# A change to a kernel

A Trainium2 kernel in raw Bass. Each change is traced through the code before it is run; then its result is given, and at the end why.

## The inputs

From the reference program:

~~~python
kernel_name = 'mk_sandwich_d2_jaxref_r8_8a5b8b'
~~~

The reference program's inputs, by name, type and shape:

~~~text
L0_attn_x: float32 [2, 512, 512]
L0_attn_Win: float32 [64, 512]
L0_attn_bin: float32 [64]
L0_attn_ln1_w: float32 [4, 64]
L0_attn_ln1_b: float32 [4, 64]
L0_attn_phz_re: float32 [4, 64]
L0_attn_phz_im: float32 [4, 64]
L0_attn_lc_re: float32 [4, 64]
L0_attn_lc_im: float32 [4, 64]
L0_attn_sc_lin: float32 [4, 64]
L0_attn_ln2_w: float32 [4, 64]
L0_attn_ln2_b: float32 [4, 64]
L0_attn_W1: float32 [4, 256, 64]
L0_attn_b1: float32 [4, 256]
L0_attn_W2: float32 [4, 64, 256]
L0_attn_b2: float32 [4, 64]
L0_attn_lnl_w: float32 [64]
L0_attn_lnl_b: float32 [64]
L0_attn_Wout: float32 [512, 64]
L0_attn_bout: float32 [512]
L0_ffn_packed_weight: int32 [512, 256]
L0_ffn_block_scales: float32 [512, 32]
L0_ffn_global_scale: float32 [1]
L0_ffn_lora_A: float32 [16, 512]
L0_ffn_lora_B: float32 [512, 16]
L1_attn_in_proj_w: float32 [512, 2048]
L1_attn_conv_w: float32 [1024, 4]
L1_attn_conv_b: float32 [1024]
L1_attn_x_proj_w: float32 [64, 1024]
L1_attn_dt_proj_w: float32 [1024, 32]
L1_attn_dt_bias: float32 [1024]
L1_attn_A_log: float32 [1024, 16]
L1_attn_D_param: float32 [1024]
L1_attn_out_proj_w: float32 [512, 1024]
L1_attn_dt_ln_w: float32 [32]
L1_attn_B_ln_w: float32 [16]
L1_attn_C_ln_w: float32 [16]
L1_ffn_w1: float32 [1792, 512]
L1_ffn_w1_scale: float32 [14, 4]
L1_ffn_w3: float32 [1792, 512]
L1_ffn_w3_scale: float32 [14, 4]
L1_ffn_w2: float32 [512, 1792]
L1_ffn_w2_scale: float32 [4, 14]
~~~

## The kernel

This version passes the check below. Parts that the changes do not touch are left out, as marked.

~~~python
from contextlib import ExitStack
import concourse.bass as bass
from concourse import mybir
F32 = mybir.dt.float32
I32 = mybir.dt.int32
ALU = mybir.AluOpType
ACT = mybir.ActivationFunctionType
AX_X = mybir.AxisListType.X
P = 128
W = 512
TOK = 1024
SEQ = 512
CH = 256
NCHUNK = TOK // CH
TB = CH // P
KT = W // P
DEPTH, DIM, DFF = 4, 64, 256
DIN, NS, RK = 1024, 16, 32
# ... lines 19 to 24 left out
DRING = 4
BRING = 3
FINE, COARSE = 32, 16
# ... lines 28 to 75 left out
    31: ["P.g11"],
}
def pieces(k, u):
    for name in AT[u]:
        who, what = name.split(".")
# ... lines 81 to 86 stand in the diff
    name = what.rstrip("0123456789")
    return name, int(what[len(name):] or 0)
SEGS = [(0, RK), (RK, RK + NS), (RK + NS, RK + 2 * NS)]
ROUNDS = range(-1, NCHUNK + 2)
def build(nc, a, out):
    ctx = ExitStack()
    with ctx:
        def sb(name, shape, dt=F32):
            return ctx.enter_context(nc.sbuf_tensor(name, shape, dt))
        def sem(name):
            return ctx.enter_context(nc.semaphore(name))
        PS = ctx.enter_context(nc.psum_tensor("PS", [P, 8, 512], F32))
        TR = (0, 1)
        MMB = (2, 3)
        GUB = (4, 5)
        YAB = (6, 7)
# ... lines 103 to 107 left out
        XR = sb("XR", [P, TOK // P, W])
        HT = sb("HT", [P, 2, KT, CH])
        XF = sb("XF", [P, KT, CH])
        LR = sb("LR", [P, TB, W])
        LP = sb("LP", [P, TB, W])
        weff = sb("weff", [P, 4, W])
        diagD = sb("diagD", [P, CT, P])
        ring = sb("ring", [P, SLOTS, 2048])
        DT = sb("DT", [P, 2, CT, CH])
        DTX = sb("DTX", [P, 2, CT, CH])
        XI = sb("XI", [P, CT, CH + 4])
        XC = sb("XC", [P, CT, CH])
        TH = sb("TH", [P, 2, CH])
        Y = sb("Y", [P, 2, TB, DIN])
        BB = sb("BB", [P, 2, 2, CH])
        DA = sb("DA", [P, DRING, HCT, CH])
        DBX = sb("DBX", [P, BRING, HCT, CH])
        H = sb("H", [P, 2, HCT, CH])
        HC = sb("HC", [P, UNITS, HCT])
        G = sb("G", [P, 2, W])
        GT = sb("GT", [P, 2, CH])
        HJ = sb("HJ", [P, 2, CH])
        SP = sb("SP", [P, TB, 64])
        SPN = sb("SPN", [P, 2, TB, 64])
        DR = sb("DR", [48, CH])
        HN = sb("HN", [P, SEQ])
        BS = sb("BS", [P, 8, TB, 6])
        MV = sb("MV", [P, 8, TB, 2])
        VE = sb("VE", [P, 8, TB])
        RS = sb("RS", [P, 8, TB])
# ... lines 138 to 140 left out
        NA = sb("NA", [P, P])
        scb = sb("scb", [P, 12 * NJ])
        cv = sb("cv", [P, CT, 3])
        XN0 = DTX[:, :, :, :].rearrange("p a c t -> p (a c t)").rearrange("p (n w) -> p n w", w=W)
        XT0 = DT[:, :, :, :].rearrange("p b (k e) t -> p b k (e t)", k=KT)
        COS = Y[:, 0, :, :].rearrange("p a (b t) -> p (a b) t", t=SEQ)
        SIN = Y[:, 1, :, :].rearrange("p a (b t) -> p (a b) t", t=SEQ)
        wk = DA[:, :, :, :].rearrange("p a c t -> p (a c t)").rearrange("p (n t) -> p n t", t=SEQ)
        wk2 = DBX[:, :, :, :].rearrange("p a c t -> p (a c t)").rearrange("p (n t) -> p n t", t=SEQ)
        hid = XC[:, :, :].rearrange("p c t -> p (c t)").rearrange("p (n t) -> p n t", t=SEQ)
        hth = H[:, :, :, :].rearrange("p a c t -> p (a c t)").rearrange("p (n t) -> p n t", t=SEQ)
        Hs, SQ, RSTD, Z, S, MR, MI = (wk[:, i, :] for i in range(7))
        T0 = wk[:, 7, :]
        UR, VI, HB = (wk2[:, i, :] for i in range(3))
        xi4 = XI[:, :, :].rearrange("p c t -> p (c t)")
        codes = LR[:, :, :].rearrange("p a t -> p (a t)").bitcast(I32).rearrange("p (h o) -> p h o", h=2)
        fieldf = LP[:, :, :].rearrange("p a t -> p (a t)").rearrange("p (h o) -> p h o", h=2)
        packed = XF[:, :, :].rearrange("p k t -> p (k t)").bitcast(I32).rearrange("p (h o) -> p h o", h=2)
        bsc = HT[:, 1, :, :].rearrange("p k t -> p (k t)").rearrange("p (h o) -> p h o", h=2)
        dtmp = wk2[:, 3:5, :]
        gsb = sb("gsb", [P, 1])
        FR = sb("FR", [P, DEPTH, FINE + 1])
        FI = sb("FI", [P, DEPTH, FINE + 1])
        CR = sb("CR", [P, DEPTH, COARSE + 1])
# ... lines 165 to 171 stand in the diff
        ident, cen_m, avg_m = C("ident"), C("cen"), C("avg")
        w1_at = BB[:, :, :, :].rearrange("p a b t -> p (a b t)")
        w2_at = G[:, 0, :]
        win_at = G[:, 1, 0:KT * DIM]
        winT = win_at.rearrange("p (k d) -> p k d", k=KT)
        w1T = w1_at.rearrange("p (l f) -> p l f", l=DEPTH)
        w2T = w2_at.rearrange("p (l f d) -> p l f d", l=DEPTH, f=2)
        woutT = wp[:, WP["wout"][0]:WP["wout"][1]]
        xpT = wp[:, WP["xp"][0]:WP["xp"][1]].rearrange("p (c e) -> p c e", c=CT)
        la_at = GT[0:16, :, :].rearrange("r a t -> r (a t)")
        loraA = la_at.rearrange("r (k i) -> r k i", k=4)
        loraB = HJ[0:16, :, :].rearrange("r a t -> r (a t)")
        dpT = lw[0:RK, :]
# ... lines 185 to 195 stand in the diff
            ffn0_prod ffn0_copied r3_stats r3_rstd x2n turned_x2 ht r2_stats r2_rstd r4_stats r4_rstd
            in_prod in_copied carry tail_kept conv conv_tanh xc
            xp_prod sp ms ms_rstd spn turned_bc dr b_stored
            dt_prod dt_split dt_log dt_ready dtx
            skip_prod skip_copied
            bb0 bb1 dbx decay states state_kept turned_h y_sum
# ... lines 202 to 206 left out
        readers = [("xt0_copied", i + 1) for i in range(8)]
# ... lines 208 to 239 left out
        def bank(name, value):
            return PS[:, MMB[mm_index[(name, value)] % 2], :]
        stream, last_use = [], {}
        for k in ROUNDS:
            for n in range(UNITS):
                for what, c in pieces(k, n):
# ... lines 246 to 249 left out
                    for it in uses:
                        if it not in last_use:
                            stream.append(it)
                        last_use[it] = (k, n)
        item = {it: q for q, it in enumerate(stream)}
# ... lines 255 to 257 left out
        def freed(kind, c, i):
            q = item[(kind, c, i)]
            return s[f"free{q % SLOTS}"], q // SLOTS + 1
        def in_done(c, m):
            return freed("ip", c, m // 2) if m % 2 else (s["in_prod"], 2 * c + m // 2 + 1)
        def z_done(c, i):
# ... lines 264 to 277 stand in the diff
            for g in range(2):
                sp.dma_start(bsc[:, g, :], a["bs"][16 * g:16 * g + 16, None, :].to_broadcast((16, 8, W))
                             ).then_inc(s["deq_in"], 16)
            sp.dma_start(gsb[:, :], a["gs"][None, :].to_broadcast((P, 1))).then_inc(s["deq_in"], 16)
            for dst, n in ((lw[:, :], "lw"), (la_at, "la"), (loraB, "lb")):
                sp.dma_start(dst, a[n]).then_inc(s["deq_in"], 16)
            sp.dma_start(scb[:, :], a["sc"][None, :].to_broadcast((P, 12 * NJ))).then_inc(s["misc_in"], 16)
            sp.dma_start(boutb[:, :], a["bout"][None, :].to_broadcast((P, W))).then_inc(s["misc_in"], 16)
            sp.dma_start(rmsb[:, :], a["rms"][None, :].to_broadcast((P, 64))).then_inc(s["misc_in"], 16)
            for j in range(NJ + 1):
                if j < NJ:
                    if j >= SLOTS:
                        sp.wait_ge(s[f"st{j % SLOTS}"], 16 * (j // SLOTS))
                    sp.dma_start(ring[:, j % SLOTS, 0:1536], a["wq"][j]).then_inc(s[f"pw{j % SLOTS}"], 16)
                if j >= 1:
                    sp.wait_ge(s["scaled"], j)
                    sp.dma_start(wsc[j - 1], ring[:, (j - 1) % SLOTS, 0:1536]).then_inc(s[f"st{(j - 1) % SLOTS}"], 16)
            for i in range(SLOTS):
                sp.wait_ge(s[f"st{i}"], 16 * len(range(i, NJ, SLOTS)))
            def fetch(q):
                kind, c, i = stream[q]
                if q >= SLOTS:
                    sp.wait_ge(*freed(*stream[q - SLOTS]))
# ... lines 301 to 304 left out
                sp.dma_start(dst, src).then_inc(s[f"ld{q % SLOTS}"], 16)
            def spread_b(c, m):
                g = 8 * c + m
                if m == 0:
                    sp.wait_ge(s["b_stored"], 16 * (c + 1))
                if g >= 2:
                    sp.wait_ge(s["dbx"], 4 * (g - 1))
# ... lines 312 to 317 left out
            for k in ROUNDS:
                for u in range(UNITS):
                    if 0 <= k < NCHUNK and u % 4 == 0 and u // 4 + 2 < NS // 2:
                        spread_b(k, u // 4 + 2)
                    for what, c in pieces(k, u):
                        if what == "turn_bc":
                            sp.wait_ge(s["dr"], c + 1)
                            sp.dma_start(b_rows[c], DR[RK:RK + NS, :]).then_inc(s["b_stored"], 16)
# ... lines 326 to 336 left out
                    for what, c in pieces(k, u):
                        if what == "result":
                            sp.wait_ge(s["result"], TB * (c + 1))
                            sp.dma_start(out.rearrange("(n p) v -> p n v", p=P)[:, TB * c:TB * c + TB, :],
                                         XR[:, TB * c:TB * c + TB, :]).then_inc(s["stored_out"], 16)
# ... lines 342 to 344 left out
            sp.wait_ge(s["stored_out"], 16 * NCHUNK)
        @block.tensor
        def _(pe):
            def turn(dst, src, srcs=4):
                for i in range(srcs):
                    last = pe.transpose(dst[:, i * P:(i + 1) * P], src(i), ident)
                return last
            def free(name, value):
                i = mm_index[(name, value)]
# ... lines 354 to 399 stand in the diff
                    if g >= 1:
                        pe.wait_ge(s["y_sum"], 2 * (g - 1) + tb + 1)
                    turn(PS[:, TR[tb], :], lambda i: H[:, g % 2, i, tb * P:(tb + 1) * P]
                         ).then_inc(s["turned_h"], 1)
            for k in ROUNDS:
                for u in range(UNITS):
                    if 0 <= k < NCHUNK:
                        scan_turn(UNITS * k + u)
                    for what, c in pieces(k, u):
# ... lines 409 to 414 stand in the diff
                                pe.matmul(bank("a_read", TB * c + tb + 1), HN[64 * b:64 * b + 64, t0:t0 + P],
                                          woutT[64 * b:64 * b + 64, :], start=True, stop=True
                                          ).then_inc(s["attn_out"], 1)
                        elif what == "turn_xn":
                            for tb in range(TB):
                                pe.wait_ge(s["xn"], TB * c + tb + 1)
                                free("xt", TB * c + tb + 1)
                                turn(bank("xt", TB * c + tb + 1),
                                     lambda e: LR[:, tb, 256 * (e // 2) + e % 2:256 * (e // 2) + 256:2]
                                     ).then_inc(s["turned_xn"], 1)
                        elif name == "ffn":
                            pe.wait_ge(s["weff_ready"], 4)
                            pe.wait_ge(s["xt"], TB * c + i + 1)
                            free("ffn0_copied", TB * c + i + 1)
                            for e in range(4):
                                last = pe.matmul(bank("ffn0_copied", TB * c + i + 1),
                                                 HT[:, c % 2, e, i * P:(i + 1) * P], weff[:, e, :],
                                                 start=e == 0, stop=e == 3)
                            last.then_inc(s["ffn0_prod"], 1)
# ... lines 434 to 439 left out
                        elif name == "in":
# ... lines 441 to 447 left out
                            for e in range(2):
                                o = ((2 * i + e) % HCT) * P
                                for kk in range(KT):
                                    last = pe.matmul(dst[:, e * CH:(e + 1) * CH], wi[:, kk, o:o + P],
                                                     HT[:, c % 2, kk, :], start=kk == 0, stop=kk == KT - 1)
                            last.then_inc(in_done(c, i)[0], 1)
                        elif what == "x_proj":
# ... lines 455 to 457 left out
                            for tb in range(TB):
                                for e in range(CT):
                                    last = pe.matmul(dst[:, 64 * tb:64 * tb + 64], XC[:, e, tb * P:(tb + 1) * P],
                                                     xpT[:, e, :], start=e == 0, stop=e == CT - 1)
                            last.then_inc(s["xp_prod"], 1)
                        elif what == "turn_bc":
# ... lines 464 to 466 left out
                            for tb in range(TB):
                                last = pe.transpose(dst[0:48, tb * P:(tb + 1) * P], SPN[:, c % 2, tb, 0:48], ident)
                            last.then_inc(s["turned_bc"], 1)
                        elif what in ("dt0", "dt1"):
                            pe.wait_ge(s["dr"], c + 1)
                            for m in (2 * i, 2 * i + 1):
                                free("dt_split", 4 * c + m + 1)
                                dst = bank("dt_split", 4 * c + m + 1)
                                for e in range(2):
                                    o = (2 * m + e) * P
                                    last = pe.matmul(dst[:, e * CH:(e + 1) * CH], dpT[:, o:o + P], DR[0:RK, :],
                                                     start=True, stop=True)
                                last.then_inc(s["dt_prod"], 1)
                        elif name == "skip":
                            pe.wait_ge(s["diag_ready"], 1)
                            for h in range(2):
                                r = 4 * c + 2 * i + h + 1
                                free("skip_copied", r)
                                for e in range(HCT):
                                    last = pe.matmul(bank("skip_copied", r)[:, e * P:(e + 1) * P],
# ... lines 487 to 489 left out
                        elif name == "z":
# ... lines 491 to 495 left out
                            for kk in range(KT):
                                last = pe.matmul(bank("z_read", 4 * c + i + 1), HT[:, c % 2, kk, tb * P:(tb + 1) * P],
# ... lines 498 to 506 left out
                        elif name == "out":
# ... lines 508 to 514 left out
                            for e in range(HCT):
                                last = pe.matmul(bank("out_copied", TB * c + tb + 1),
# ... lines 517 to 520 left out
                            elif h == 1:
                                last.then_inc(s["out_prod"], 1)
# ... lines 523 to 528 left out
                        elif name == "g":
# ... lines 530 to 535 left out
                            for e in range(2):
                                for kk in range(KT):
                                    last = pe.matmul(PS[:, GUB[g % 2], e * CH:(e + 1) * CH],
                                                     ring[:, slot, (e * KT + kk) * P:(e * KT + kk + 1) * P],
                                                     XF[:, kk, :], start=kk == 0, stop=kk == KT - 1)
                            last.then_inc(s["gu_prod"], 1)
                        elif name == "w":
# ... lines 543 to 547 left out
                            for tb in range(TB):
                                last = pe.matmul(PS[:, YAB[tb], :], HJ[:, g % 2, tb * P:(tb + 1) * P],
                                                 ring[:, slot, 1024:1536], start=i == 0, stop=i == NJ - 1)
                            last.then_inc(freed("w", c, i)[0], 1)
        @block.scalar
        def _(act):
            step = [0]
            def link(ins):
# ... lines 556 to 561 stand in the diff
            act.wait_ge(s["unit"], 1)
            link(act.activation(pz[:, 1, :], pz[:, 0, :], ACT.Ln))
# ... lines 564 to 590 stand in the diff
                if u == 0:
                    act.wait_ge(s["dt_ready"], k + 1)
                    if k == 0:
                        act.wait_ge(s["na_exp"], 1)
                if g >= DRING:
                    act.wait_ge(s["states"], g - DRING + 1)
                for i in range(HCT):
                    ct = HCT * h + i
                    last = act.activation(DA[:, g % DRING, i, :], DT[:, k % 2, ct, :], ACT.Exp,
                                          scale=NA[:, ct * NS + n:ct * NS + n + 1])
                last.then_inc(s["decay"], 1)
            for k in ROUNDS:
                for u in range(UNITS):
# ... lines 604 to 609 left out
                    for what, c in pieces(k, u):
                        name, i = parts(what)
                        if what == "turn_xn":
                            for tb in range(TB):
# ... lines 614 to 616 left out
                                if c == 1 and tb == 0:
                                    act.wait_ge(s["weff_ready"], 4)
                                act.activation(HT[:, c % 2, :, tb * P:(tb + 1) * P],
                                               bank("xt", TB * c + tb + 1).rearrange("p (k t) -> p k t", k=KT),
                                               ACT.Copy).then_inc(s["xt"], 1)
# ... lines 622 to 654 left out
                        elif what in ("dt0", "dt1"):
# ... lines 656 to 659 left out
                            for m in (2 * i, 2 * i + 1):
                                act.wait_ge(s["dt_prod"], 4 * c + m + 1)
                                src = bank("dt_split", 4 * c + m + 1)
                                for e in range(2):
# ... lines 664 to 666 left out
                                    last = act.activation(DT[:, c % 2, ct, :], src[:, e * CH:(e + 1) * CH],
# ... lines 668 to 700 left out
                        elif name == "out" and i % 2:
# ... lines 702 to 705 left out
                            if c == 0 and tb == 0:
                                act.wait_ge(s["weff_ready"], 4)
                            act.activation(LP[:, tb, :], bank("out_copied", TB * c + tb + 1), ACT.Copy
                                           ).then_inc(s["out_copied"], 1)
                        elif what == "turn_x3":
                            for tb in range(TB):
# ... lines 712 to 714 left out
                                act.activation(XF[:, :, tb * P:(tb + 1) * P],
                                               bank("xf", TB * c + tb + 1).rearrange("p (k t) -> p k t", k=KT),
                                               ACT.Copy).then_inc(s["xf"], 1)
# ... lines 718 to 724 left out
                        elif what == "y_done":
                            act.wait_ge(*freed("w", c, NJ - 1))
                            act.wait_ge(s["turned_x3"], TB * (c + 1))
                            for tb in range(TB):
                                act.activation(LP[:, tb, :], PS[:, YAB[tb], :], ACT.Copy).then_inc(s["y_copied"], 1)
        @block.gpsimd
        def _(pool):
            step = [0]
            def link(ins):
                step[0] += 1
                ins.then_inc(s["pool_step"], 1)
                pool.wait_ge(s["pool_step"], step[0])
            link(pool.memset(half[:, :], -0.5))
            pool.memset(cv[:, :, :], 0.0)
            link(pool.memset(HC[:, :, :], 0.0))
            pool.wait_ge(s["cst_in"], 16)
# ... lines 741 to 748 stand in the diff
            pool.wait_ge(s["misc_in"], 48)
            for j in range(NJ):
                pool.wait_ge(s[f"pw{j % SLOTS}"], 16 * (j // SLOTS + 1))
                w = ring[:, j % SLOTS, 0:1536].rearrange("p (q m) -> p q m", q=12)
                pool.tensor_tensor(w, w, scb[:, 12 * j:12 * j + 12][:, :, None].to_broadcast((P, 12, P)), ALU.mult
# ... lines 754 to 767 left out
            def keep(g):
                pool.wait_ge(s["states"], g + 1)
                pool.tensor_copy(HC[:, g % UNITS, :], H[:, g % 2, :, CH - 1]).then_inc(s["state_kept"], 1)
# ... lines 771 to 795 left out
        def _(dve):
            step = [0]
            def mark(ins):
                step[0] += 1
                ins.then_inc(s["dve_step"], 1)
            def settle():
                dve.wait_ge(s["dve_step"], step[0])
            def link(ins):
                mark(ins)
                settle()
            def tt(o, x, y, op):
                return dve.tensor_tensor(o, x, y, op)
            def ts(o, x, s1, s2, op0, op1=None):
                return dve.tensor_scalar(o, x, s1, s2, op0) if op1 is None else dve.tensor_scalar(o, x, s1, s2, op0, op1)
            def stt(o, x, sc, y, op0, op1):
                return dve.scalar_tensor_tensor(o, x, sc, y, op0, op1)
            def stats(src, i, eps, done):
                for tb in range(TB):
                    mark(dve.bn_stats(BS[:, i, tb, :], src(tb)))
                settle()
                for tb in range(TB):
                    mark(dve.bn_aggr(MV[:, i, tb, :], BS[:, i, tb, :]))
                settle()
                ts(VE[:, i, :], MV[:, i, :, 1], eps, None, ALU.add).then_inc(s[done], 1)
            def normalise(dst, src, i, tb):
                return ts(dst, src, MV[:, i, tb, 0:1], RS[:, i, tb:tb + 1], ALU.subtract, ALU.mult)
            dve.wait_ge(s["cst_in"], 16)
            re, im = C("phz_re"), C("phz_im")
            mark(tt(pz[:, 2, :], re, re, ALU.mult))
            mark(tt(pz[:, 3, :], im, im, ALU.mult))
            settle()
            link(tt(pz[:, 4, :], pz[:, 2, :], pz[:, 3, :], ALU.add))
# ... lines 828 to 834 stand in the diff
                link(tt(pz[:, 9, :], pz[:, 9, :], pz[:, 0, :], ALU.mult))
                link(ts(pz[:, 9, :], pz[:, 9, :], -0.5, 1.5, ALU.mult, ALU.add))
                link(tt(pz[:, 1, :], pz[:, 1, :], pz[:, 9, :], ALU.mult))
            tt(pz[:, 7, :], pz[:, 4, :], pz[:, 1, :], ALU.mult).then_inc(s["unit"], 1)
            link(tt(pz[:, 10, :], pz[:, 1, :], pz[:, 5, :], ALU.mult))
            for F in (FR, CR):
                mark(dve.memset(F[:, :, 0:1], 1.0))
            for F in (FI, CI):
                mark(dve.memset(F[:, :, 0:1], 0.0))
            mark(tt(FR[:, :, 1], re, pz[:, 10, :], ALU.mult))
            mark(tt(FI[:, :, 1], im, pz[:, 10, :], ALU.mult))
            settle()
# ... lines 847 to 853 left out
            def cmul(outs, x, y, shape):
                (xr, xi), (yr, yi) = x, y
                n = 1
                for d in shape:
                    n *= d
                tmp = [t[:, 0:n] for t in tt4]
                if len(shape) == 2:
                    tmp = [t.rearrange("p (a b) -> p a b", a=shape[0]) for t in tmp]
                mark(tt(tmp[0], xr, yr, ALU.mult))
                mark(tt(tmp[1], xi, yi, ALU.mult))
                mark(tt(tmp[2], xr, yi, ALU.mult))
                mark(tt(tmp[3], xi, yr, ALU.mult))
                settle()
                mark(tt(outs[0], tmp[0], tmp[1], ALU.subtract))
                mark(tt(outs[1], tmp[2], tmp[3], ALU.add))
                settle()
            def powers(R, I, top):
                m = 1
                while m < top:
                    bc = (P, DEPTH, m)
                    cmul((R[:, :, m + 1:2 * m + 1], I[:, :, m + 1:2 * m + 1]),
# ... lines 875 to 969 stand in the diff
                dve.wait_ge(s["dbx"], g + 1)
                if g >= 2:
                    dve.wait_ge(s["turned_h"], 2 * (g - 1))
                    dve.wait_ge(s["state_kept"], g - 1)
                for i in range(HCT):
                    first = HC[:, u, i:i + 1] if k % 2 else 0.0
                    last = dve.tensor_tensor_scan(H[:, g % 2, i, :], DA[:, g % DRING, i, :], DBX[:, g % BRING, i, :],
                                                  first, ALU.mult, ALU.add)
                last.then_inc(s["states"], 1)
            def add_y(g):
# ... lines 980 to 983 left out
                for tb in range(TB):
# ... lines 985 to 989 left out
                    stt(y, PS[:, TR[tb], :], cn, y, ALU.mult, ALU.add).then_inc(s["y_sum"], 1)
# ... lines 991 to 1133 left out
    one = np.zeros((P, P), np.float32)
# ... lines 1135 to 1153 left out
    packed = v[F0 + "packed_weight"].astype(np.int32).T.reshape(2, P, W)
# ... lines 1155 to 1174 left out
~~~

## The check

Each version is built for the chip and then run in the instruction-level simulator with its race detector on. The run must end, and the outputs must be finite and agree with the reference within bounds. A version can fail by a data race, a semaphore race, a deadlock, NaN or inf, wrong values, a read of memory that it has not written, or a refusal by the build. The simulator fills memory that was never written with NaN and refuses most reads of bytes that still belong to an earlier tile.

## Change 1, to the kernel above

~~~diff
--- before.py
+++ after.py
@@ -81,6 +81,17 @@
         c = k + {"R": 1, "P": -1, "Q": -2}[who]
         if 0 <= c < NCHUNK:
             yield what, c
+STEPS0 = [(l, what) for l in range(DEPTH) for what in ("cen1", "var1", "exp1", "mix", "cen2", "var2", "hide", "ffn")]
+STEPS0 += [(DEPTH, "cen1"), (DEPTH, "var1")]
+LAG = 4
+ORDER0 = []
+for _i in range(len(STEPS0) + LAG):
+    for _h in (0, 1):
+        if 0 <= _i - LAG * _h < len(STEPS0):
+            ORDER0.append(STEPS0[_i - LAG * _h] + (_h,))
+PAIRS0 = (0, 2, 1, 3)
+LORA_LAYER, LORA_AT = (2, 1), ("var1", "mix", "hide", "ffn")
+UNPACK = 16
 RSTD_OF = {"a_norm": ("r1", 0), "x1": ("r2", 1), "f_stats": ("r3", 2), "x2": ("r4", 3),
            "o_stats": ("p5", 4), "x3": ("p6", 5), "y_stats": ("p7", 6)}
 def parts(what):
@@ -165,7 +176,7 @@
         CI = sb("CI", [P, DEPTH, COARSE + 1])
         tt4 = [xi4[:, i * 512:(i + 1) * 512] for i in range(4)]
         pz = sb("pz", [P, 16, DEPTH])
-        b1h = sb("b1h", [P, 8])
+        b1n = sb("b1n", [P, 8])
         def C(name, i=None):
             lo, hi = CST[name]
             return cst[:, lo:hi] if i is None else cst[:, lo + i:lo + i + 1]
@@ -185,11 +196,12 @@
         convw = C("conv_w").rearrange("p (c k) -> p c k", c=CT)
         wsc = nc.dram_tensor("w_scaled", (NJ, P, 1536), F32, kind="Internal").ap()
         b_rows = nc.dram_tensor("b_rows", (NCHUNK, NS, CH), F32, kind="Internal").ap()
-        names = """cst_in x_in0 x_in1 w_in deq_in misc_in
+        names = """cst_in x_in0 x_in1 x_in2 x_in3 w_in deq_in misc_in
             pw0 pw1 pw2 scaled st0 st1 st2
             unit tables table_in half_set
-            ln0_stats ln0_rstd xn0 xn0_turned xt0_copied h_in
-            h_new centred squared variance rstd0 normed tanh0 hidden_sum hidden ffn_sum hn
+            ln0_stats ln0_rstd xn0 xn0_turned xt0_copied h_in powers
+            h_new0 centred0 squared0 variance0 rstd0 normed0 exped0 clamped0 sigmoid0 hidden_sum0 hidden0 ffn_sum0 hn0
+            h_new1 centred1 squared1 variance1 rstd1 normed1 exped1 clamped1 sigmoid1 hidden_sum1 hidden1 ffn_sum1 hn1
             lora_prod weff_ready diag_ready na_ready na_exp
             ld0 ld1 ld2 free0 free1 free2
             attn_out a_read r1_stats r1_rstd xn turned_xn xt
@@ -264,14 +276,20 @@
             return freed("ip", c, 2 + i // 2) if i % 2 else (s["z_prod"], 2 * c + i // 2 + 1)
         def out_done(c, tb):
             return freed("op", c, 1) if tb else (s["out_prod"], c + 1)
+        NB = [PS[:, h, 0:CH] for h in range(2)]
+        VB = [PS[:, h, CH:2 * CH] for h in range(2)]
+        HID = [PS[:, 4 + 2 * h:6 + 2 * h, :].rearrange("p b (f t) -> p b f t", f=2) for h in range(2)]
+        def half_cols(h):
+            return slice(h * CH, (h + 1) * CH)
         block = ctx.enter_context(nc.Block())
         @block.sync
         def _(sp):
             sp.dma_start(cst[:, :], a["cst"]).then_inc(s["cst_in"], 16)
-            for b in range(2):
-                sp.dma_start(XR[:, 4 * b:4 * b + 4, :],
-                             a["x"].rearrange("(n p) v -> p n v", p=P)[:, 4 * b:4 * b + 4, :]
-                             ).then_inc(s[f"x_in{b}"], 16)
+            for h in range(2):
+                for b in range(2):
+                    n = 4 * b + 2 * h
+                    sp.dma_start(XR[:, n:n + 2, :], a["x"].rearrange("(n p) v -> p n v", p=P)[:, n:n + 2, :]
+                                 ).then_inc(s[f"x_in{2 * b + h}"], 16)
             for dst, n in ((w1_at, "w1"), (w2_at, "w2"), (win_at, "win"), (wp[:, :], "wp")):
                 sp.dma_start(dst, a[n]).then_inc(s["w_in"], 16)
             sp.dma_start(packed, a["packed"].rearrange("h p o -> p h o")).then_inc(s["deq_in"], 16)
@@ -354,46 +372,49 @@
                 if i >= 2:
                     pe.wait_ge(s[readers[i - 2][0]], readers[i - 2][1])
             pe.wait_ge(s["cst_in"], 16)
-            for t in range(TOK // P):
-                pe.wait_ge(s["xn0"], t + 1)
-                free("xt0_copied", t + 1)
-                turn(bank("xt0_copied", t + 1), lambda i: XN0[:, t, i * P:(i + 1) * P]).then_inc(s["xn0_turned"], 1)
+            for i in range(TOK // P):
+                t = 2 * PAIRS0[i // 2] + i % 2
+                pe.wait_ge(s["xn0"], i + 1)
+                free("xt0_copied", i + 1)
+                turn(bank("xt0_copied", i + 1), lambda e: XN0[:, t, e * P:(e + 1) * P]).then_inc(s["xn0_turned"], 1)
             pe.wait_ge(s["w_in"], 64)
-            pe.wait_ge(s["xt0_copied"], 8)
-            for b in range(2):
-                for kk in range(KT):
-                    last = pe.matmul(PS[64 * b:64 * b + 64, 0, :], winT[:, kk, :], XT0[:, b, kk, :],
-                                     start=kk == 0, stop=kk == KT - 1)
-            last.then_inc(s["h_in"], 1)
-            def norm0(i):
-                pe.wait_ge(s["h_new"], i + 1)
-                pe.matmul(PS[:, 0, :], cen_m, Hs, start=True, stop=True).then_inc(s["centred"], 1)
-                pe.wait_ge(s["squared"], i + 1)
-                pe.matmul(PS[:, 1, :], avg_m, SQ, start=True, stop=True).then_inc(s["variance"], 1)
-            for l in range(DEPTH):
-                norm0(2 * l)
-                if l == 1:
+            for h in range(2):
+                pe.wait_ge(s["xt0_copied"], 4 * (h + 1))
+                for b in range(2):
+                    for kk in range(KT):
+                        last = pe.matmul(NB[h][64 * b:64 * b + 64, :], winT[:, kk, :],
+                                         XT0[:, b, kk, half_cols(h)], start=kk == 0, stop=kk == KT - 1)
+                last.then_inc(s["h_in"], 1)
+            for l, what, h in ORDER0:
+                at = half_cols(h)
+                if what in ("cen1", "cen2"):
+                    i = 2 * l + (what == "cen2")
+                    pe.wait_ge(s[f"h_new{h}"], i + 1)
+                    pe.matmul(NB[h], cen_m, Hs[:, at], start=True, stop=True).then_inc(s[f"centred{h}"], 1)
+                elif what in ("var1", "var2"):
+                    i = 2 * l + (what == "var2")
+                    pe.wait_ge(s[f"squared{h}"], i + 1)
+                    pe.matmul(VB[h], avg_m, SQ[:, at], start=True, stop=True).then_inc(s[f"variance{h}"], 1)
+                elif what == "hide":
+                    pe.wait_ge(s[f"normed{h}"], 2 * l + 2)
+                    for f in range(2):
+                        for b in range(2):
+                            last = pe.matmul(HID[h][:, b, f, :], w1T[64 * b:64 * b + 64, l, f * P:(f + 1) * P],
+                                             Z[64 * b:64 * b + 64, at], start=True, stop=True)
+                    last.then_inc(s[f"hidden_sum{h}"], 1)
+                elif what == "ffn":
+                    for b in range(2):
+                        for f in range(2):
+                            pe.wait_ge(s[f"hidden{h}"], 2 * l + f + 1)
+                            last = pe.matmul(VB[h][64 * b:64 * b + 64, :], w2T[:, l, f, :], hid[:, 2 * b + f, at],
+                                             start=f == 0, stop=f == 1)
+                    last.then_inc(s[f"ffn_sum{h}"], 1)
+                if (l, h) == LORA_LAYER and what in LORA_AT:
+                    i = LORA_AT.index(what)
                     pe.wait_ge(s["deq_in"], 16 * 7)
-                    for i in range(4):
-                        free("weff_ready", i + 1)
-                        pe.matmul(bank("weff_ready", i + 1), loraA[:, i, :], loraB, start=True, stop=True
-                                  ).then_inc(s["lora_prod"], 1)
-                norm0(2 * l + 1)
-                pe.wait_ge(s["normed"], 3 * l + 3)
-                for b in range(2):
-                    for f in range(2):
-                        if l:
-                            pe.wait_ge(s["hidden"], 4 * (l - 1) + 2 * b + f + 1)
-                        pe.matmul(PS[:, 4 + 2 * b + f, :], w1T[64 * b:64 * b + 64, l, f * P:(f + 1) * P],
-                                  Z[64 * b:64 * b + 64, :], start=True, stop=True).then_inc(s["hidden_sum"], 1)
-                for b in range(2):
-                    for f in range(2):
-                        pe.wait_ge(s["hidden"], 4 * l + 2 * b + f + 1)
-                        last = pe.matmul(PS[64 * b:64 * b + 64, 1, :], w2T[:, l, f, :], hid[:, 2 * b + f, :],
-                                         start=f == 0, stop=f == 1)
-                last.then_inc(s["ffn_sum"], 1)
-            norm0(2 * DEPTH)
-            pe.wait_ge(s["hn"], 1)
+                    free("weff_ready", i + 1)
+                    pe.matmul(bank("weff_ready", i + 1), loraA[:, i, :], loraB, start=True, stop=True
+                              ).then_inc(s["lora_prod"], 1)
             def scan_turn(g):
                 pe.wait_ge(s["states"], g + 1)
                 for tb in range(TB):
@@ -409,6 +430,7 @@
                         name, i = parts(what)
                         b = c // 2
                         if what == "attn_out":
+                            pe.wait_ge(s[f"hn{c % 2}"], 1)
                             for tb in range(TB):
                                 free("a_read", TB * c + tb + 1)
                                 t0 = (c % 2) * CH + tb * P
@@ -556,6 +578,9 @@
                 step[0] += 1
                 ins.then_inc(s["act_step"], 1)
                 act.wait_ge(s["act_step"], step[0])
+            act.add_instruction(mybir.InstLoadActFuncSet(
+                name=nc.get_next_instruction_name(), act_func_set_id=6, ins=[], outs=[],
+                engine=mybir.EngineType.Activation))
             act.wait_ge(s["cst_in"], 16)
             link(act.activation(NA[:, :], C("A_log"), ACT.Exp))
             act.mul(NA[:, :], NA[:, :], -1.0).then_inc(s["na_exp"], 1)
@@ -564,27 +589,39 @@
             act.activation(pz[:, 1, :], pz[:, 1, :], ACT.Exp, scale=-0.5).then_inc(s["table_in"], 1)
             act.wait_ge(s["unit"], 2)
             act.activation(pz[:, 8, :], pz[:, 7, :], ACT.Exp, scale=-2.0).then_inc(s["table_in"], 1)
-            for t in range(TOK // P):
-                act.wait_ge(s["xn0_turned"], t + 1)
+            for i in range(TOK // P):
+                t = 2 * PAIRS0[i // 2] + i % 2
+                act.wait_ge(s["xn0_turned"], i + 1)
                 act.activation(XT0[:, t // 4, :, (t % 4) * P:(t % 4 + 1) * P],
-                               bank("xt0_copied", t + 1).rearrange("p (k t) -> p k t", k=KT), ACT.Copy
+                               bank("xt0_copied", i + 1).rearrange("p (k t) -> p k t", k=KT), ACT.Copy
                                ).then_inc(s["xt0_copied"], 1)
-            def norm0(i):
-                act.wait_ge(s["centred"], i + 1)
-                act.activation(SQ, PS[:, 0, :], ACT.Square).then_inc(s["squared"], 1)
-                act.wait_ge(s["variance"], i + 1)
-                link(act.activation(RSTD, PS[:, 1, :], ACT.Ln, bias=C("eps")))
-                act.activation(RSTD, RSTD, ACT.Exp, scale=-0.5).then_inc(s["rstd0"], 1)
-            for l in range(DEPTH):
-                norm0(2 * l)
-                act.wait_ge(s["normed"], 3 * l + 2)
-                act.activation(T0, Z, ACT.Tanh, scale=0.5).then_inc(s["tanh0"], 1)
-                norm0(2 * l + 1)
-                for m in range(4):
-                    act.wait_ge(s["hidden_sum"], 4 * l + m + 1)
-                    act.activation(hth[:, m, :], PS[:, 4 + m, :], ACT.Tanh, scale=0.5,
-                                   bias=b1h[:, 2 * l + m % 2:2 * l + m % 2 + 1]).then_inc(s["tanh0"], 1)
-            norm0(2 * DEPTH)
+            for l, what, h in ORDER0:
+                at = half_cols(h)
+                if what in ("cen1", "cen2"):
+                    act.wait_ge(s[f"centred{h}"], 2 * l + (what == "cen2") + 1)
+                    act.activation(SQ[:, at], NB[h], ACT.Square).then_inc(s[f"squared{h}"], 1)
+                elif what in ("var1", "var2"):
+                    act.wait_ge(s[f"variance{h}"], 2 * l + (what == "var2") + 1)
+                    link(act.activation(RSTD[:, at], VB[h], ACT.Ln, bias=C("eps")))
+                    act.activation(RSTD[:, at], RSTD[:, at], ACT.Exp, scale=-0.5).then_inc(s[f"rstd{h}"], 1)
+                elif what == "exp1":
+                    act.wait_ge(s[f"normed{h}"], 2 * l + 1)
+                    act.activation(T0[:, at], Z[:, at], ACT.Exp, scale=-1.0).then_inc(s[f"exped{h}"], 1)
+                elif what == "mix":
+                    act.wait_ge(s[f"clamped{h}"], 3 * l + 1)
+                    link(act.activation(T0[:, at], T0[:, at], ACT.Ln, bias=1.0))
+                    act.activation(T0[:, at], T0[:, at], ACT.Exp, scale=-1.0).then_inc(s[f"sigmoid{h}"], 1)
+                elif what == "hide":
+                    act.wait_ge(s[f"hidden_sum{h}"], l + 1)
+                    for f in range(2):
+                        act.activation(hth[:, f::2, at], HID[h][:, :, f, :], ACT.Exp, scale=-1.0,
+                                       bias=b1n[:, 2 * l + f:2 * l + f + 1]).then_inc(s[f"exped{h}"], 1)
+                elif what == "ffn":
+                    for f in range(2):
+                        act.wait_ge(s[f"clamped{h}"], 3 * l + 2 + f)
+                        link(act.activation(hth[:, f::2, at], hth[:, f::2, at], ACT.Ln, bias=1.0))
+                        act.activation(hth[:, f::2, at], hth[:, f::2, at], ACT.Exp, scale=-1.0
+                                       ).then_inc(s[f"sigmoid{h}"], 1)
             def decays(g):
                 k, u = g // UNITS, g % UNITS
                 n, h = u // 2, u % 2
@@ -741,8 +778,24 @@
             def rstd(st, v, dst, src, n, done):
                 pool.wait_ge(s[st], v)
                 pool.tensor_tensor(dst, src, half[:, 0:n], ALU.pow).then_inc(s[done], 1)
-            for i in range(4):
-                rstd("ln0_stats", i + 1, RS[:, i, :], VE[:, i, :], TB, "ln0_rstd")
+            for i, j in enumerate(PAIRS0):
+                rstd("ln0_stats", i + 1, RS[:, j, :], VE[:, j, :], TB, "ln0_rstd")
+            pool.wait_ge(s["powers"], 1)
+            for l in range(DEPTH):
+                shape = (P, COARSE, FINE)
+                cr = CR[:, l, 0:COARSE][:, :, None].to_broadcast(shape)
+                ci = CI[:, l, 0:COARSE][:, :, None].to_broadcast(shape)
+                fr = FR[:, l, 0:FINE][:, None, :].to_broadcast(shape)
+                fi = FI[:, l, 0:FINE][:, None, :].to_broadcast(shape)
+                cos_l, sin_l, t_cos, t_sin = (t.rearrange("p (a b) -> p a b", a=COARSE)
+                                              for t in (COS[:, l, :], SIN[:, l, :], tt4[0], tt4[1]))
+                pool.tensor_tensor(cos_l, cr, fr, ALU.mult)
+                pool.tensor_tensor(sin_l, cr, fi, ALU.mult)
+                pool.tensor_tensor(t_cos, ci, fi, ALU.mult)
+                link(pool.tensor_tensor(t_sin, ci, fr, ALU.mult))
+                pool.tensor_tensor(cos_l, cos_l, t_cos, ALU.subtract)
+                pool.tensor_tensor(sin_l, sin_l, t_sin, ALU.add).then_inc(s["tables"], 1)
+                pool.wait_ge(s["tables"], l + 1)
             for ct in range(CT):
                 last = pool.tensor_scalar(diagD[:, ct, :], ident, C("D", ct), None, ALU.mult)
             last.then_inc(s["diag_ready"], 1)
@@ -828,7 +881,7 @@
             ts(pz[:, 0, :], pz[:, 4, :], 1e-19, None, ALU.max).then_inc(s["unit"], 1)
             mark(ts(pz[:, 5, :], pz[:, 4, :], 1e-19, None, ALU.is_gt))
             mark(ts(pz[:, 6, :], pz[:, 4, :], 1e-19, None, ALU.is_le))
-            mark(ts(b1h[:, :], C("b1"), 0.5, None, ALU.mult))
+            ts(b1n[:, :], C("b1"), -1.0, None, ALU.mult).then_inc(s["half_set"], 1)
             dve.wait_ge(s["table_in"], 1)
             for _ in range(2):
                 link(tt(pz[:, 9, :], pz[:, 1, :], pz[:, 1, :], ALU.mult))
@@ -875,95 +928,107 @@
                          (R[:, :, 1:m + 1], I[:, :, 1:m + 1]),
                          (R[:, :, m:m + 1].to_broadcast(bc), I[:, :, m:m + 1].to_broadcast(bc)), (DEPTH, m))
                     m *= 2
-            for i in range(4):
-                if i % 2 == 0:
-                    dve.wait_ge(s[f"x_in{i // 2}"], 16)
-                stats(lambda tb: XR[:, 2 * i + tb, :], i, 1e-5, "ln0_stats")
-            for i in range(4):
+            for j in PAIRS0:
+                dve.wait_ge(s[f"x_in{j}"], 16)
+                stats(lambda tb: XR[:, 2 * j + tb, :], j, 1e-5, "ln0_stats")
+            for i, j in enumerate(PAIRS0):
                 dve.wait_ge(s["ln0_rstd"], i + 1)
                 for tb in range(TB):
-                    normalise(XN0[:, 2 * i + tb, :], XR[:, 2 * i + tb, :], i, tb).then_inc(s["xn0"], 1)
+                    normalise(XN0[:, 2 * j + tb, :], XR[:, 2 * j + tb, :], j, tb).then_inc(s["xn0"], 1)
             powers(FR, FI, FINE)
             mark(dve.tensor_copy(CR[:, :, 1], FR[:, :, FINE]))
             link(dve.tensor_copy(CI[:, :, 1], FI[:, :, FINE]))
             powers(CR, CI, COARSE)
-            def table(l):
-                shape = (P, COARSE, FINE)
-                cr = CR[:, l, 0:COARSE][:, :, None].to_broadcast(shape)
-                ci = CI[:, l, 0:COARSE][:, :, None].to_broadcast(shape)
-                fr = FR[:, l, 0:FINE][:, None, :].to_broadcast(shape)
-                fi = FI[:, l, 0:FINE][:, None, :].to_broadcast(shape)
-                cmul((COS[:, l, :].rearrange("p (a b) -> p a b", a=COARSE),
-                      SIN[:, l, :].rearrange("p (a b) -> p a b", a=COARSE)), (cr, ci), (fr, fi), (COARSE, FINE))
             cmul((pz[:, 13, :], pz[:, 14, :]), (C("lc_re"), C("lc_im")), (FR[:, :, 1], FI[:, :, 1]), (DEPTH,))
             link(ts(pz[:, 14, :], pz[:, 14, :], -1.0, None, ALU.mult))
-            dve.wait_ge(s["h_in"], 1)
-            ts(Hs, PS[:, 0, :], C("bin"), None, ALU.add).then_inc(s["h_new"], 1)
-            def unpack(par):
-                if par == 0:
-                    dve.wait_ge(s["deq_in"], 16 * 7)
+            ts(pz[:, 15, :], pz[:, 12, :], 1.0, None, ALU.mult).then_inc(s["powers"], 1)
+            for h in range(2):
+                dve.wait_ge(s["h_in"], h + 1)
+                ts(Hs[:, half_cols(h)], NB[h], C("bin"), None, ALU.add).then_inc(s[f"h_new{h}"], 1)
+            def unpack(step):
+                par, step = step // 8, step % 8
                 w = weff[:, :, :].rearrange("p (h e) o -> p e h o", e=2)[:, par, :, :]
-                link(ts(codes, packed, 4 * par, 7, ALU.logical_shift_right, ALU.bitwise_and))
-                mark(ts(w, codes, 0.5, None, ALU.mult))
-                mark(ts(fieldf, codes, 4.0, 0.0, ALU.subtract, ALU.max))
-                mark(ts(dtmp, codes, 6.0, 0.0, ALU.subtract, ALU.max))
                 settle()
-                link(stt(w, fieldf, 0.5, w, ALU.mult, ALU.add))
-                mark(tt(w, w, dtmp, ALU.add))
-                mark(ts(codes, packed, 4 * par + 3, 1, ALU.logical_shift_right, ALU.bitwise_and))
-                settle()
-                mark(ts(fieldf, codes, -2.0, 1.0, ALU.mult, ALU.add))
-                link(tt(dtmp, bsc, w, ALU.mult))
-                link(tt(w, dtmp, fieldf, ALU.mult))
-                link(ts(w, w, gsb[:, 0:1], None, ALU.mult))
-            def add_lora(i):
-                dve.wait_ge(s["lora_prod"], i + 1)
-                tt(weff[:, i, :], weff[:, i, :], bank("weff_ready", i + 1), ALU.add).then_inc(s["weff_ready"], 1)
-            for l in range(DEPTH):
-                table(l)
-                dve.wait_ge(s["rstd0"], 2 * l + 1)
-                tt(S, PS[:, 0, :], RSTD, ALU.mult).then_inc(s["normed"], 1)
-                dve.wait_ge(s["normed"], 3 * l + 1)
-                if l:
-                    dve.wait_ge(s["hidden_sum"], 4 * l)
-                ts(Z, S, C("ln1_w", l), C("ln1_b", l), ALU.mult, ALU.add).then_inc(s["normed"], 1)
-                dve.wait_ge(s["tanh0"], 5 * l + 1)
-                link(stt(S, T0, 1.0, Z, ALU.add, ALU.mult))
-                mark(stt(MR, S, 0.5, COS[:, l, :], ALU.mult, ALU.mult))
-                mark(stt(MI, S, 0.5, SIN[:, l, :], ALU.mult, ALU.mult))
-                settle()
-                decay = pz[:, 12, l:l + 1].to_broadcast((P, SEQ))
-                mark(dve.tensor_tensor_scan(UR, decay, MR, pz[:, 13, l:l + 1], ALU.mult, ALU.add))
-                mark(dve.tensor_tensor_scan(VI, decay, MI, pz[:, 14, l:l + 1], ALU.mult, ALU.add))
-                settle()
-                mark(tt(UR, UR, COS[:, l, :], ALU.mult))
-                mark(tt(VI, VI, SIN[:, l, :], ALU.mult))
-                settle()
-                link(tt(UR, UR, VI, ALU.add))
-                stt(Hs, UR, C("scl", l), Hs, ALU.mult, ALU.add).then_inc(s["h_new"], 1)
-                dve.wait_ge(s["h_new"], 2 * l + 2)
-                mark(ts(HB, Hs, C("b2", l), None, ALU.add))
-                if l == 0:
-                    unpack(0)
-                    unpack(1)
-                if l == 1:
-                    for i in range(4):
-                        add_lora(i)
-                dve.wait_ge(s["rstd0"], 2 * l + 2)
-                link(tt(S, PS[:, 0, :], RSTD, ALU.mult))
-                ts(Z, S, C("ln2_w", l), C("ln2_b", l), ALU.mult, ALU.add).then_inc(s["normed"], 1)
-                for m in range(4):
-                    bias = C("b1", 2 * l + m % 2)
-                    dve.wait_ge(s["tanh0"], 5 * l + 2 + m)
-                    link(stt(hth[:, m, :], PS[:, 4 + m, :], bias, hth[:, m, :], ALU.add, ALU.mult))
-                    if l:
-                        dve.wait_ge(s["ffn_sum"], l)
-                    stt(hid[:, m, :], PS[:, 4 + m, :], bias, hth[:, m, :], ALU.add, ALU.add).then_inc(s["hidden"], 1)
-                dve.wait_ge(s["ffn_sum"], l + 1)
-                stt(Hs, PS[:, 1, :], 0.5, HB, ALU.mult, ALU.add).then_inc(s["h_new"], 1)
-            dve.wait_ge(s["rstd0"], 2 * DEPTH + 1)
-            link(tt(S, PS[:, 0, :], RSTD, ALU.mult))
-            ts(HN[:, :], S, C("lnl_w"), C("lnl_b"), ALU.mult, ALU.add).then_inc(s["hn"], 1)
+                if step == 0:
+                    if par == 0:
+                        dve.wait_ge(s["deq_in"], 16 * 7)
+                    mark(ts(codes, packed, 4 * par, 7, ALU.logical_shift_right, ALU.bitwise_and))
+                elif step == 1:
+                    mark(ts(w, codes, 0.5, None, ALU.mult))
+                    mark(ts(fieldf, codes, 4.0, 0.0, ALU.subtract, ALU.max))
+                elif step == 2:
+                    mark(ts(dtmp, codes, 6.0, 0.0, ALU.subtract, ALU.max))
+                elif step == 3:
+                    mark(stt(w, fieldf, 0.5, w, ALU.mult, ALU.add))
+                elif step == 4:
+                    mark(tt(w, w, dtmp, ALU.add))
+                    mark(ts(codes, packed, 4 * par + 3, 1, ALU.logical_shift_right, ALU.bitwise_and))
+                elif step == 5:
+                    mark(ts(fieldf, codes, -2.0, 1.0, ALU.mult, ALU.add))
+                    mark(tt(dtmp, bsc, w, ALU.mult))
+                elif step == 6:
+                    mark(tt(w, dtmp, fieldf, ALU.mult))
+                else:
+                    mark(ts(w, w, gsb[:, 0:1], None, ALU.mult))
+            unpacked = 0
+            for l, what, h in ORDER0:
+                at = half_cols(h)
+                if what in ("cen1", "cen2"):
+                    continue
+                if what in ("var1", "var2"):
+                    i = 2 * l + (what == "var2")
+                    dve.wait_ge(s[f"rstd{h}"], i + 1)
+                    link(tt(S[:, at], NB[h], RSTD[:, at], ALU.mult))
+                    if l == DEPTH:
+                        ts(HN[:, at], S[:, at], C("lnl_w"), C("lnl_b"), ALU.mult, ALU.add).then_inc(s[f"hn{h}"], 1)
+                    else:
+                        ln = "ln" + what[-1]
+                        ts(Z[:, at], S[:, at], C(ln + "_w", l), C(ln + "_b", l), ALU.mult, ALU.add
+                           ).then_inc(s[f"normed{h}"], 1)
+                elif what == "exp1":
+                    dve.wait_ge(s[f"exped{h}"], 3 * l + 1)
+                    ts(T0[:, at], T0[:, at], 1e18, None, ALU.min).then_inc(s[f"clamped{h}"], 1)
+                elif what == "mix":
+                    dve.wait_ge(s[f"sigmoid{h}"], 3 * l + 1)
+                    link(tt(S[:, at], T0[:, at], Z[:, at], ALU.mult))
+                    if h == 0:
+                        dve.wait_ge(s["tables"], l + 1)
+                    mark(tt(MR[:, at], S[:, at], COS[:, l, at], ALU.mult))
+                    mark(tt(MI[:, at], S[:, at], SIN[:, l, at], ALU.mult))
+                    settle()
+                    decay = pz[:, 12, l:l + 1].to_broadcast((P, CH))
+                    first = [pz[:, 13, l:l + 1], pz[:, 14, l:l + 1]] if h == 0 else [UR[:, CH - 1:CH], VI[:, CH - 1:CH]]
+                    mark(dve.tensor_tensor_scan(UR[:, at], decay, MR[:, at], first[0], ALU.mult, ALU.add))
+                    mark(dve.tensor_tensor_scan(VI[:, at], decay, MI[:, at], first[1], ALU.mult, ALU.add))
+                    settle()
+                    mark(tt(MR[:, at], UR[:, at], COS[:, l, at], ALU.mult))
+                    mark(tt(MI[:, at], VI[:, at], SIN[:, l, at], ALU.mult))
+                    settle()
+                    link(tt(MR[:, at], MR[:, at], MI[:, at], ALU.add))
+                    stt(Hs[:, at], MR[:, at], C("scl", l), Hs[:, at], ALU.mult, ALU.add).then_inc(s[f"h_new{h}"], 1)
+                    dve.wait_ge(s[f"h_new{h}"], 2 * l + 2)
+                    mark(ts(HB[:, at], Hs[:, at], C("b2", l), None, ALU.add))
+                elif what == "hide":
+                    for f in range(2):
+                        dve.wait_ge(s[f"exped{h}"], 3 * l + 2 + f)
+                        ts(hth[:, f::2, at], hth[:, f::2, at], 1e18, None, ALU.min).then_inc(s[f"clamped{h}"], 1)
+                else:
+                    for f in range(2):
+                        dve.wait_ge(s[f"sigmoid{h}"], 3 * l + 2 + f)
+                        stt(hid[:, f::2, at], HID[h][:, :, f, :], C("b1", 2 * l + f), hth[:, f::2, at],
+                            ALU.add, ALU.mult).then_inc(s[f"hidden{h}"], 1)
+                    dve.wait_ge(s[f"ffn_sum{h}"], l + 1)
+                    settle()
+                    tt(Hs[:, at], VB[h], HB[:, at], ALU.add).then_inc(s[f"h_new{h}"], 1)
+                if l < 2 and unpacked < UNPACK:
+                    unpack(unpacked)
+                    unpacked += 1
+                if (l, h) == LORA_LAYER and what in LORA_AT:
+                    i = LORA_AT.index(what)
+                    if i == 0:
+                        settle()
+                    dve.wait_ge(s["lora_prod"], i + 1)
+                    tt(weff[:, i, :], weff[:, i, :], bank("weff_ready", i + 1), ALU.add).then_inc(s["weff_ready"], 1)
             def scan(g):
                 k, u = g // UNITS, g % UNITS
                 dve.wait_ge(s["decay"], g + 1)
~~~

### Trace

1. Hunks in order.
- Module: `STEPS0`, `LAG = 4`, `ORDER0`, `PAIRS0 = (0,2,1,3)`, `LORA_LAYER`, `LORA_AT`, `UNPACK`.
- SBUF: `b1h` becomes `b1n`, same shape.
- Names: x_in2, x_in3, `powers`, and a per-half set of 13 semaphores.
- PSUM views: `NB[h]` and `VB[h]` are the two halves of bank h; `HID[h]` is banks 4+2h and 5+2h.
- SP: XR loaded as four pairs.
- PE: transposes in pair order, h_in per half, `ORDER0` loop, LoRA at (2,1), `hn` wait moved into attn_out.
- ACT: table load, exp/ln sigmoid, `ORDER0` loop.
- Pool: builds COS/SIN with tt4[0], tt4[1].
- DVE: `b1n` incs `half_set`; pair order; halves; unpack in 16 steps.

2. Loads. (h,b) gives n = 4b+2h on `x_in{2b+h}`; with j = 2b+h, n = 2j. DVE waits `x_in{j}` and reads tiles 2j, 2j+1. Each semaphore has one DMA of 16. They agree for j = 0, 2, 1, 3.

3. Transposes. DVE's xn0 increments follow tiles 0,1,4,5,2,3,6,7. PE at i=2 has t = 2*PAIRS0[1] = 4 and waits xn0 3, so it matches; ACT uses the same t. After xt0_copied 4, tiles 0,1,4,5 fill columns 0:256 of both b, which is `half_cols(0)`. After 8 the rest is in. Pool's rstd uses VE/RS index j with count i+1, matching the stats order.

4. Semaphore counts per half. h_new: 1 at the start, 2l+2 in mix, 2l+3 in ffn; PE waits 2l+1 in cen1 and 2l+2 in cen2. exped, clamped and sigmoid take one in exp1/mix and two in hide/ffn, so 3l+1, then 3l+2+f: l=0 gives 1,2,3; l=3 gives 10,11,12. normed waits are 2l+1 and 2l+2. squared reaches 9 at (4, cen1), variance and rstd at (4, var1), where PE waits squared 8+1. hidden is 2l+f+1, with ffn_sum and hidden_sum l+1. All match.

5. Can in-order engines block one another? All walk `ORDER0`. Trip 0 is (0,cen1,0); h=1 enters at trip 4, paired with (0,cen2,0). Within one entry the chains are PE to ACT to DVE for var, ACT to DVE for exp1, PE to ACT to DVE for hide, and ACT to DVE to PE to DVE for ffn. Cen adds PE to ACT, mix ACT to DVE and the LoRA steps PE to DVE; the remaining waits between these loops name an earlier entry or the start, for example clamped 3l+1 in mix comes from exp1. No cycle results.

6. Do PE and readers meet in bank h? The Trainium skill's PSUM page says two engines in the same bank and quadrant collide even at different columns. cen writes NB; ACT's Square finishes before `squared` frees PE to write VB; ACT's Ln finishes before DVE reads NB. PE's next write is cen2, waiting h_new, which DVE raises after the linked read of NB. ffn writes VB after `hidden`, when NB has no reader, and DVE reads VB before h_new. Halves use separate banks. That closes it.

7. Bits. `start=True` on VB clears bits for the whole bank, but NB's result is a finished single matmul and its data stay. In ffn, b=0 and b=1 write different quadrants and each group closes before the next. In h_in also. HID matmuls are single with start and stop.

8. Hide: b=0 and b=1 are different row tiles (partitions 0-63 and 64-127). The output `HID[h][:, b, f, :]` puts b in separate banks (4 and 5 for h=0, 6 and 7 for h=1), so row tiles do not share one. ACT waits for the last matmul. DVE reads HID in ffn only after waiting exped 3l+3, so ACT's reads are over. The next layer's hide waits normed 2l+4, after ffn_sum.

9. Maths. T0 = exp(-Z), min 1e18, ln(1+T0), exp(-) is the sigmoid. `b1n = -b1` gives exp(-(x+b1)). DVE multiplies (HID+b1) by it, so both 0.5 factors rightly vanish. hth[:, f::2] is slots f and f+2, that is 2b+f, which is what PE reads. Bias 1.0 is an immediate value to the function; operands have one PSUM input each.

10. Scan carry. h=1 mix of layer l is at trip i+4, h=0 mix of layer l+1 at i+8. UR[:, 255:256] therefore still holds layer l; products now go to MR and MI, leaving UR raw, and `settle()` follows the scan. The old code multiplied UR in place; that would have broken the carry, and it is gone.

11. Same-engine hazards on DVE. S is linked. Z-ts reading S is unmarked, but the next writer of S waits sigmoid, hence normed. HB is marked and settled in ffn before its read. Hs in mix reads the ffn result, which rstd orders through PE. RSTD and SQ are rewritten by ACT only after h_new and the following centred.

12. Pool tables. `powers` follows the last cmul, so DVE has finished with tt4 and FR/CR. Pool writes four products, links the last, combines, and waits `tables` l+1 before rewriting t_cos. DVE waits tables l+1 at h=0; h=1 comes later on the same queue. Pool gives ln0_rstd before waiting `powers`, so DVE can reach it.

13. Unpack. Non-cen entries with l<2 number 24, so 16 steps finish before (2,var1,1). Each step starts with `settle()`. Step 4 rewrites codes after step 2 read it; step 5 rewrites dtmp after step 4 read it; step 6 reads dtmp and fieldf. Par 1 repeats. `settle()` precedes the first LoRA add. deq_in 112 is seven DMAs, issued without waits.

14. Removed waits. PE no longer waits for all of hn. attn_out of chunk c reads HN columns of half c%2 and waits hn{c%2}. While h=1 finishes in bank 1, PE may run only on banks 2 and 3, whose `free` waits need weff_ready; banks 0 and 1 need `states`, produced later on DVE.
`b1n` is no longer marked; ACT reads it after later DVE increments on the strict FIFO queue. Whether `half_set` has a user in omitted lines is not visible; nothing printed waits on it.

15. The table load names set 6; the Trainium skill gives no numbers for sets, and the builder's handling is unseen. Semaphores rise by 18, the printed names being near a hundred against the 256 on the core, of which some are reserved.

16. No fault is established. The riskiest new access is h=1's scan start from UR/VI of the other half, closed by `settle()` and the lag of four. The remaining doubt is the explicit table load. The forecast is a pass.

Verdict before the run: it passes the check (chance of passing: 80 in 100).

### Result

The version passed the check.

## Why change 1 passed

A near version failed with a data race:

~~~text
PsumBankConflict: PSUM bank conflict (core 0): PE WRITE(PS) and the earlier PE WRITE(PS) both use PSUM bank 4, partitions 0-31, and nothing orders them: the earlier instruction is PE instruction #55 and engine PE is only synchronized with PE instructions through #53. PSUM collision: two Tensor Engine matmuls from different row tiles (stationary operands at SBUF partitions 0 and 64, tiling mode 64x128) write the same PSUM bank quadrant (partitions 0-127 and 0-127) without ordering. The PE array runs different row tiles of one tiling mode concurrently; on trn2 this is NRT error 1004 (PSUM_COLLISION) at 4 or more fp32 columns per matmul and silently wrong sums at 1-2 columns.
[cut]
~~~

From that version to this one (the hunks that bear on the fault; 3 others are left out):

~~~diff
--- before.py
+++ after.py
@@ -278,5 +279,5 @@
         NB = [PS[:, h, 0:CH] for h in range(2)]
         VB = [PS[:, h, CH:2 * CH] for h in range(2)]
-        HID = [PS[:, 4 + 2 * h:6 + 2 * h, :].rearrange("p f (b t) -> p f b t", b=2) for h in range(2)]
+        HID = [PS[:, 4 + 2 * h:6 + 2 * h, :].rearrange("p b (f t) -> p b f t", f=2) for h in range(2)]
         def half_cols(h):
             return slice(h * CH, (h + 1) * CH)
@@ -395,17 +396,11 @@
                     pe.wait_ge(s[f"squared{h}"], i + 1)
                     pe.matmul(VB[h], avg_m, SQ[:, at], start=True, stop=True).then_inc(s[f"variance{h}"], 1)
-                    if l == 2 and what == "var2" and h == 0:
-                        pe.wait_ge(s["deq_in"], 16 * 7)
-                        for i in range(4):
-                            free("weff_ready", i + 1)
-                            pe.matmul(bank("weff_ready", i + 1), loraA[:, i, :], loraB, start=True, stop=True
-                                      ).then_inc(s["lora_prod"], 1)
                 elif what == "hide":
                     pe.wait_ge(s[f"normed{h}"], 2 * l + 2)
                     for f in range(2):
                         for b in range(2):
-                            last = pe.matmul(HID[h][:, f, b, :], w1T[64 * b:64 * b + 64, l, f * P:(f + 1) * P],
+                            last = pe.matmul(HID[h][:, b, f, :], w1T[64 * b:64 * b + 64, l, f * P:(f + 1) * P],
                                              Z[64 * b:64 * b + 64, at], start=True, stop=True)
-                        last.then_inc(s[f"hidden_sum{h}"], 1)
+                    last.then_inc(s[f"hidden_sum{h}"], 1)
                 elif what == "ffn":
                     for b in range(2):
@@ -612,7 +613,7 @@
                     act.activation(T0[:, at], T0[:, at], ACT.Exp, scale=-1.0).then_inc(s[f"sigmoid{h}"], 1)
                 elif what == "hide":
+                    act.wait_ge(s[f"hidden_sum{h}"], l + 1)
                     for f in range(2):
-                        act.wait_ge(s[f"hidden_sum{h}"], 2 * l + f + 1)
-                        act.activation(hth[:, f::2, at], HID[h][:, f, :, :], ACT.Exp, scale=-1.0,
+                        act.activation(hth[:, f::2, at], HID[h][:, :, f, :], ACT.Exp, scale=-1.0,
                                        bias=b1n[:, 2 * l + f:2 * l + f + 1]).then_inc(s[f"exped{h}"], 1)
                 elif what == "ffn":
@@ -1015,5 +1016,5 @@
                     for f in range(2):
                         dve.wait_ge(s[f"sigmoid{h}"], 3 * l + 2 + f)
-                        stt(hid[:, f::2, at], HID[h][:, f, :, :], C("b1", 2 * l + f), hth[:, f::2, at],
+                        stt(hid[:, f::2, at], HID[h][:, :, f, :], C("b1", 2 * l + f), hth[:, f::2, at],
                             ALU.add, ALU.mult).then_inc(s[f"hidden{h}"], 1)
                     dve.wait_ge(s[f"ffn_sum{h}"], l + 1)
~~~

The riskiest place is the hidden-layer matmul. Its stationary operand `w1T[64 * b:64 * b + 64, ...]` starts at partition 0 or 64, so `b` picks the row tile, and both tiles write all 128 partitions of PSUM. What keeps it right is `HID[h]` rearranged as `"p b (f t) -> p b f t"`: `b` picks the bank (4 or 5 for h=0, 6 or 7 for h=1) and `f` only the 256-column half. Two writes to one bank then come from the same row tile.

The near version had `"p f (b t) -> p f b t"` and wrote `HID[h][:, f, b, :]`, so b=0 and b=1 at f=0, h=0 both went to bank 4 with nothing between them. The message names bank 4, stationary partitions 0 and 64, and PE #55 with order known only through #53; the pair is likely those two matmuls. The deciding rule is in the message and in the Trainium skill's PSUM page: different row tiles must not write one bank at once, and software must order them. The kernel before the change gave each matmul its own bank, `4 + 2 * b + f`. With `b` as the bank, `hidden_sum` now follows all four matmuls, and ACT and DVE read `HID[h][:, :, f, :]` to match.

The trace in hindsight. The forecast was right. Step 8 decided it: row tiles b=0 and b=1 go to banks 4 and 5, or 6 and 7.

Step 11 is false in "the next writer of S waits sigmoid". That holds from `var1` to `mix`; after `var2` the next writer is the next layer's `var1`, which waits `rstd` 2l+3. The order still holds, since that count follows `h_new`, `ffn_sum`, `hidden`, `hidden_sum` and `normed`.

Step 14 rests partly on left-out lines for `half_set` and the later banks, and step 15 on unseen builder handling of the table load. The result settles the table load and the unmarked `b1n` for the checker only; a chip was not run.

To carry over. When a change packs matmuls of one tiling mode whose stationary operands start at different partitions into fewer PSUM banks, list row tile against bank for each: where they write the same partition quadrant, the index that picks the row tile must also pick the bank, unless a wait or an explicit drain orders the writes.
